# Graph layer with mean aggregation, edge attention and batch norms

A Trainium2 kernel in raw Bass, and a series of changes to it. Each change is traced through the code, then its result is given.

Each engine has its own instruction stream in a block, and explicit semaphores order the streams. `prepare` pads the edge lists and builds index tables; `aggregate` and `attend` then walk groups of 256 edges, with GpSimd gathering rows by indirect DMA, VectorE making one-hot matrices and TensorE using them to sum into PSUM. The SBUF buffer `sums` keeps, for each window of 128 nodes, 512 feature columns and 8 weight columns. `attended` divides each window by its weights, adds rows of `h1_d` and gathers column sums and sums of squares; `finish` scales each window by `A_bc`, adds the shifted `x1` and stores to `out`. Both run over four rotating SBUF buffers, and their semaphores `made` and `done` start at `NB`, which is 4, so that the first four loads need not wait.

## The inputs

The reference program's inputs, by name, type and shape:

~~~text
x: float32 [6250, 512]
src: int32 [100000]
dst: int32 [100000]
L0_gnn_W_l: float32 [512, 512]
L0_gnn_b_l: float32 [512]
L0_gnn_W_r: float32 [512, 512]
L0_gnn_gamma: float32 [512]
L0_gnn_beta: float32 [512]
L1_gnn_virt_h: float32 [1, 512]
L1_gnn_virt_edge_index: int32 [2, 1]
L1_gnn_Wq: float32 [512, 512]
L1_gnn_Wk: float32 [512, 512]
L1_gnn_Wv: float32 [512, 512]
L1_gnn_bn_gamma: float32 [512]
L1_gnn_bn_beta: float32 [512]
~~~

## The kernel

This version passes the check below. Parts that the changes do not touch are left out, as marked.

~~~python
from contextlib import ExitStack
import concourse.bass as bass
from concourse import mybir
F32 = mybir.dt.float32
F32R = mybir.dt.float32r
I32 = mybir.dt.int32
I16 = mybir.dt.int16
F16 = mybir.dt.float16
ALU = mybir.AluOpType
ACT = mybir.ActivationFunctionType
AX = mybir.AxisListType.X
ds = bass.ds
P = 128
EPS = 1e-5
HEADS = 8
def build(nc, x, src, dst, W_l, b_l, W_r, gamma0, beta0, Wq, Wk, Wv, gamma1, beta1, out):
    N, D = x.shape
    E = src.shape[0]
    DH = D // HEADS
    KC = D // P
    WINDOWS = -(-N // P)
    LAST = N - (WINDOWS - 1) * P
    WIDTH = D + HEADS
    G = 2
    GE = G * P
    GROUPS = -(-E // GE)
    U = 8
    H = 2
    ITERS = -(-(GROUPS + WINDOWS - 1) // U)
    STEPS = ITERS * U
    TCH = -(-(STEPS + U) // P)
    TS = TCH * P
    TAIL = (GROUPS + 1) * GE - E
    OUTSIDE = 1 << 14
    PAIRS = WINDOWS // 2
    NB = 4
    FOURS = WINDOWS // NB
    assert WINDOWS * WIDTH < 1 << 15 and N <= OUTSIDE and WINDOWS == 2 * PAIRS + 1 == NB * FOURS + 1 and TS <= 512 and GROUPS <= 512 and D == 512
    src_pad = nc.dram_tensor("src_pad", (GROUPS + 1, GE), I32).ap()
    dst_pad = nc.dram_tensor("dst_pad", (GROUPS + 1, GE), I32).ap()
    y_d = nc.dram_tensor("y_d", (WINDOWS * P, 2 * D), F16).ap()
    h1_d = nc.dram_tensor("h1_d", (WINDOWS * P, D), F32).ap()
    x1_d = nc.dram_tensor("x1_d", (WINDOWS * P, D), F32).ap()
    kv_d = nc.dram_tensor("kv_d", (WINDOWS * P, 2 * D), F32).ap()
    def sb(ctx, name, shape, dt=F32):
        return ctx.enter_context(nc.sbuf_tensor(name, shape, dt))
    def pb(ctx, name, shape):
        return ctx.enter_context(nc.psum_tensor(name, shape, F32))
    life = ExitStack()
    def sem(name):
        return life.enter_context(nc.semaphore(name))
    def sems(name, n):
        return [sem(f"{name}{k}") for k in range(n)]
    with life:
        sums = sb(life, "sums", [P, WINDOWS * WIDTH])
        src_t = sb(life, "src_t", [P, TS * G], I32)
        rel_t = sb(life, "rel_t", [P, TS * G])
        col_t = sb(life, "col_t", [1, TS], I16)
        par_t = sb(life, "par_t", [1, TS], I16)
        new_t = sb(life, "new_t", [1, TS], I16)
        zero = sb(life, "zero", [1, D], F32R)
        ident = sb(life, "ident", [P, P])
        ones = sb(life, "ones", [P, P])
        lane = sb(life, "lane", [P, P])
        early = ExitStack()
        win_t = sb(early, "win_t", [1, TS], I16)
        alone_count = sem("alone_count")
        def alone(eng):
            eng.sem_inc(alone_count, 1)
        def window(w, width=D):
            return sums[:, ds(w * WIDTH, width)]
        def nc_block():
            def run(program):
                with nc.Block() as block:
                    program(block)
            return run
        def prepare():
            with ExitStack() as ctx:
                fill = sb(ctx, "fill", [1, 2, TAIL], I32)
                first_i = sb(ctx, "first_i", [1, GROUPS], I32)
                first = sb(ctx, "first", [1, GROUPS])
                bound = sb(ctx, "bound", [P, 1])
                part = sb(ctx, "part", [P, 1])
                before = sb(ctx, "before", [P, GROUPS])
                cnt = sb(ctx, "cnt", [P, 1])
                pos = sb(ctx, "pos", [P, 1])
                step = sb(ctx, "step", [P, TS])
                passed = sb(ctx, "passed", [P, TS])
                grp = sb(ctx, "grp", [1, TS])
                grp_c = sb(ctx, "grp_c", [1, TS])
                neg = sb(ctx, "neg", [1, TS])
                win = sb(ctx, "win", [1, TS])
                grp_col = sb(ctx, "grp_col", [P, TCH], I32)
                win_col = sb(ctx, "win_col", [P, TCH])
                eidx = sb(ctx, "eidx", [P, 2, TCH, GE], I32)
                rel = sb(ctx, "rel", [P, TCH, GE])
                idf = sb(ctx, "idf", [P, TCH, GE])
                ps_f = pb(ctx, "ps_f", [P, 512])
                ps_b = pb(ctx, "ps_b", [P, 512])
                ps_c = pb(ctx, "ps_c", [P, 512])
                ps_t = [pb(ctx, f"ps_t{k}", [P, 512]) for k in range(2)]
                filled, padded, got_first = sem("filled"), sem("padded"), sem("got_first")
                made, const = sem("made"), sem("const")
                first_f, first_b, counted = sem("first_f"), sem("first_b"), sem("counted")
                summed_b, table_row, cols_ps, cols_sb = sem("summed_b"), sem("table_row"), sem("cols_ps"), sem("cols_sb")
                rows_got, masked, turned, stored = sem("rows_got"), sem("masked"), sem("turned"), sem("stored")
                chain = sem("chain")
                @nc_block()
                def _(block):
                    @block.sync
                    def _(sp):
                        sp.dma_start(first_i[:, :], dst[:].rearrange("(a e) -> a e", a=1)[:, 0:E:GE],
                                     allow_slow_non_contiguous=True).then_inc(got_first, 16)
                        for pad, given in ((src_pad, src), (dst_pad, dst)):
                            flat = pad.rearrange("a b -> (a b)")
                            sp.dma_start(flat[0:E].rearrange("(a b) -> a b", a=16),
                                         given[:].rearrange("(a b) -> a b", a=16)).then_inc(padded, 16)
                        sp.wait_ge(filled, 2)
                        for k, pad in enumerate((src_pad, dst_pad)):
                            flat = pad.rearrange("a b -> (a b)")
                            sp.dma_start(flat[E:E + TAIL].rearrange("(a b) -> a b", a=1),
                                         fill[:, k, :]).then_inc(padded, 16)
                    @block.gpsimd
                    def _(pool):
                        nc.gpsimd.memset(fill[:, 0, :], 0).then_inc(filled, 1)
                        nc.gpsimd.memset(fill[:, 1, :], WINDOWS * P).then_inc(filled, 1)
                        nc.gpsimd.memset(ident[:, :], 0.0).then_inc(made, 1)
                        nc.gpsimd.memset(ones[:, :], 1.0).then_inc(const, 1)
                        exact = dict(allow_small_or_imprecise_dtypes=True)
                        nc.gpsimd.iota(bound[:, :], pattern=[[0, 1]], base=P, channel_multiplier=P, **exact).then_inc(const, 1)
                        nc.gpsimd.iota(part[:, :], pattern=[[0, 1]], base=0, channel_multiplier=1, **exact).then_inc(const, 1)
                        nc.gpsimd.iota(step[:, :], pattern=[[1, TS]], base=0, channel_multiplier=0, **exact).then_inc(const, 1)
                        nc.gpsimd.iota(lane[:, :], pattern=[[1, P]], base=0, channel_multiplier=0, **exact).then_inc(const, 1)
                        pool.wait_ge(made, 1)
                        nc.gpsimd.affine_select(out=ident[:, :], in_=ident[:, :], compare_op=ALU.not_equal, fill=1.0,
                                                base=0, pattern=[[-1, P]], channel_multiplier=1).then_inc(const, 1)
                        pool.wait_ge(padded, 64)
                        pool.wait_ge(cols_sb, 1)
                        for c in range(TCH):
                            for k, pad in enumerate((src_pad, dst_pad)):
                                pool.indirect_dma_start(
                                    eidx[:, k, c, :], None, pad[:, :],
                                    bass.IndirectOffsetOnAxis(grp_col[:, c:c + 1], 0)).then_inc(rows_got, 16)
                    @block.tensor
                    def _(pe):
                        pe.wait_ge(const, 6)
                        pe.wait_ge(first_f, 1)
                        nc.tensor.matmul(ps_f[:, 0:GROUPS], ones[0:1, :], first[0:1, :], start=True, stop=True).then_inc(first_b, 1)
                        pe.wait_ge(counted, 1)
                        nc.tensor.matmul(ps_b[:, 0:TS], ones[0:WINDOWS - 1, :], passed[0:WINDOWS - 1, :],
                                         start=True, stop=True).then_inc(summed_b, 1)
                        pe.wait_ge(table_row, 1)
                        for k, row in enumerate((grp_c, win)):
                            for c in range(TCH):
                                last = nc.tensor.matmul(ps_c[:, 2 * (k * TCH + c):2 * (k * TCH + c) + 1],
                                                        row[0:1, c * P:(c + 1) * P], ones[0:1, 0:1], start=True, stop=True)
                        last.then_inc(cols_ps, 1)
                        for n, (table, c) in enumerate((t, c) for t in range(2) for c in range(TCH)):
                            if n < TCH:
                                pe.wait_ge(masked, c + 1)
                            if n >= 2:
                                pe.wait_ge(stored, n - 1)
                            given = (rel, idf)[table][:, c, :]
                            for g in range(G):
                                last = nc.tensor.transpose(ps_t[n % 2][:, g * P:(g + 1) * P],
                                                           given[:, g * P:(g + 1) * P], ident[:, :])
                            last.then_inc(turned, 1)
                    @block.vector
                    def _(dve):
                        done = [0]
                        def then(ins):
                            done[0] += 1
                            ins.then_inc(chain, 1)
                            dve.wait_ge(chain, done[0])
                        dve.wait_ge(const, 6)
                        dve.wait_ge(got_first, 16)
# ... lines 177 to 197 left out
                        dve.sem_inc(cols_sb, 1)
                        dve.wait_ge(rows_got, 16 * 2 * TCH)
                        for c in range(TCH):
                            then(nc.vector.tensor_scalar(rel[:, c, :], eidx[:, 1, c, :], win_col[:, c:c + 1], None, ALU.subtract))
                            nc.vector.tensor_copy(idf[:, c, :], eidx[:, 0, c, :]).then_inc(masked, 1)
                        for n, (table, c) in enumerate((t, c) for t in range(2) for c in range(TCH)):
                            dve.wait_ge(turned, n + 1)
                            to = (rel_t, src_t)[table][:, c * P * G:(c + 1) * P * G]
                            nc.vector.tensor_copy(to.rearrange("p (s g) -> p g s", g=G),
                                                  ps_t[n % 2][:, 0:GE].rearrange("p (g s) -> p g s", g=G)).then_inc(stored, 1)
        def dense(A_bc, C_bc):
            M = 3
            given = (Wq, Wk, Wv)
            with ExitStack() as ctx:
# ... lines 212 to 239 left out
                def later(w):
                    return not isinstance(w, int) or w >= 2
                def q_part(w, part):
                    return slots[:, ds(w * 2 * WIDTH + part * D, D)]
                @nc_block()
                def _(block):
                    @block.sync
                    def _(sp):
# ... lines 248 to 251 left out
                        def keep(w, par):
                            sp.wait_ge(h_made, w + 1)
                            sp.dma_start(x1_d[ds(w * P, P), :], x1[:, par, :]).then_inc(kept[par], 16)
                            sp.dma_start(h1_d[ds(w * P, P), :], h[:, par, :]).then_inc(kept[par], 16)
                        def store(w, par):
# ... lines 257 to 284 left out
                    def _(pool):
                        def shift(w, i, par):
                            pool.wait_ge(x_in[par], 16 * (i + 1))
                            nc.gpsimd.tensor_tensor(x_sb[:, par, :], x_sb[:, par, :], C_bc[:, :], ALU.add).then_inc(t_sum, 1)
                        with pool.Fori(0, PAIRS) as i:
                            for par in range(2):
                                shift(2 * i + par, i, par)
                        shift(WINDOWS - 1, PAIRS, 0)
                    @block.vector
                    def _(dve):
# ... lines 295 to 300 left out
                        dve.wait_ge(grown, 1)
                        nc.vector.tensor_scalar(grow[:, 0, :], norm2, -1.0, float(199 << 23), ALU.mult, ALU.add).then_inc(grown, 1)
                        nc.vector.tensor_scalar(grow[:, 1, :], norm2, float(52 << 23), None, ALU.add).then_inc(grown, 1)
                        dve.wait_ge(grown, 3)
                        for k in range(2):
                            dve.wait_ge(w_in[k], 16)
                            nc.vector.tensor_tensor(w_st[k][:, :, :], w_st[k][:, :, :],
                                                    grow[:, k, :].bitcast(F32).unsqueeze(1).to_broadcast([P, KC, D]),
                                                    ALU.mult).then_inc(w_grown, 1)
                        for k in range(M):
                            for c in range(KC):
                                part_low(k * KC + c, w_st[k % 2][:, c, :], w_lo[:, k, c, :], w_hi[:, k, c, :], w_high, w_split)
                        def statistics(w, i, par):
                            at = w * 6
                            def then(ins, k):
                                ins.then_inc(normal, 1)
                                dve.wait_ge(normal, at + k)
                            if later(w):
                                dve.wait_ge(kept[par], 32 * i)
# ... lines 320 to 325 left out
                            then(nc.vector.bn_aggr(mv[:, :], st[:, :]), 4)
                            nc.vector.tensor_scalar(sd[:, :], mv[:, 1:2], EPS, None, ALU.add).then_inc(var_ready, 1)
                            dve.wait_ge(dev_ready, w + 1)
                            if later(w):
# ... lines 330 to 334 left out
                        def split_h(w, par):
                            if later(w):
                                dve.wait_ge(made, M * (w - 1))
                            part_low(w, ps_t[par][:, :], hT_lo[:, par, :], hT_hi[:, par, :], high, split)
                        def read(w, i, par):
                            dve.wait_ge(made, M * w + 2)
                            if later(w):
                                dve.wait_ge(stored[par], 16 * i)
# ... lines 343 to 364 left out
                    def _(act):
                        act.wait_ge(w_in[0], 16)
                        for c in range(KC):
                            if c >= 2:
                                act.wait_ge(w_normed, c - 1)
                            nc.scalar.activation(x1[:, c % 2, :], w_st[0][:, c, :], ACT.Square).then_inc(w_squared, 1)
                        for k in range(M):
                            for c in range(KC):
# ... lines 373 to 377 left out
                        def norm(w, i, par):
# ... lines 379 to 384 left out
                            nc.scalar.activation(h[:, par, :], x1[:, par, :], ACT.Relu, bias=nb[:, par:par + 1],
                                                 scale=rs[:, par:par + 1]).then_inc(h_made, 1)
                        def high_h(w, par):
                            act.wait_ge(turned, w + 1)
# ... lines 389 to 683 left out
        def aggregate(w_r16, bias, S1, S2):
            with ExitStack() as ctx:
# ... lines 686 to 700 left out
                IN_FLUSH = 8
                @nc_block()
                def _(block):
                    @block.gpsimd
                    def _(pool):
                        for s in range(STEPS):
                            u = s % U
                            pool.wait_ge(ps_made, s + 1)
                            for g in range(G):
                                m = s * G + g
                                pool.indirect_dma_start(rows[:, u, g, :], None, y_d[0:N, :],
                                                        bass.IndirectOffsetOnAxis(src_t[:, m:m + 1], 0)).then_inc(rows_in[u], 16)
                    @block.vector
                    def _(dve):
# ... lines 715 to 719 left out
                        def one_hot(i, u):
                            s = i * U + u
                            dve.wait_ge(ps_made, s + 1)
                            nc.vector.tensor_tensor(hot[:, u, :, :], lane[:, :].unsqueeze(1).to_broadcast([P, G, P]),
                                                    rel_t[:, ds(s * G, G)].unsqueeze(2).to_broadcast([P, G, P]),
                                                    ALU.is_equal).then_inc(hot_made, 1)
                        def flush(w, at, par, n=P):
                            to = sums[:, ds(at, D)]
                            base = w * IN_FLUSH
                            nc.vector.tensor_scalar(rd[:, :], psc[:, ds(par, 1)], 1.0, None, ALU.max).then_inc(flushing, 1)
                            dve.wait_ge(flushing, base + 1)
                            nc.vector.reciprocal(rd[:, :], rd[:, :]).then_inc(flushing, 1)
                            nc.vector.scalar_tensor_tensor(zb[:, :], psz[:, ds(par, D)], 2.0 ** -15, bias[:, :],
                                                           ALU.mult, ALU.add).then_inc(flushing, 1)
                            dve.wait_ge(flushing, base + 3)
                            nc.vector.scalar_tensor_tensor(pre[:, :], pss[:, ds(par, D)], rd[:, 0:1], zb[:, :],
                                                           ALU.mult, ALU.add).then_inc(flushing, 1)
                            dve.wait_ge(flushing, base + 4)
                            dve.sem_inc(flushed, 1)
                            nc.vector.tensor_scalar(to, pre[:, :], 0.0, None, ALU.max).then_inc(flushing, 1)
                            dve.wait_ge(flushing, base + 5)
                            kept = sums[0:n, ds(at, D)]
                            nc.vector.tensor_tensor(S1[0:n, :], S1[0:n, :], kept, ALU.add).then_inc(flushing, 1)
                            nc.vector.tensor_tensor(sq[0:n, :], kept, kept, ALU.mult).then_inc(flushing, 1)
                            dve.wait_ge(flushing, base + 7)
                            nc.vector.tensor_tensor(S2[0:n, :], S2[0:n, :], sq[0:n, :], ALU.add).then_inc(flushing, 1)
                        def flush_before(s):
                            [new] = load_values(mybir.EngineType.DVE, new_t, s, 1, 1)
# ... lines 748 to 766 left out
                    def _(pe):
                        pe.sem_inc(ps_made, U)
                        def open_window(w, at, par):
                            pe.wait_ge(flushed, w + 1)
                            nc.tensor.matmul(pss[:, ds(par, D)], zero[0:1, 0:P], zero[0:1, :], start=True, stop=False, skip_group_check=True)
# ... lines 772 to 812 left out
        def batch_norm(tag, before, gamma, beta, after):
            with ExitStack() as ctx:
# ... lines 815 to 821 left out
                after(A_bc, C_bc)
        def coefficients(tag, gamma, beta, S1, S2, A_bc, C_bc, unscale=None):
            with ExitStack() as ctx:
                gb = sb(ctx, "gb" + tag, [1, 2, D])
# ... lines 826 to 830 left out
                def _(block):
                    @block.sync
                    def _(sp):
                        for k, v in enumerate((gamma, beta)):
                            sp.dma_start(gb[:, k, :], v[:].rearrange("(a n) -> a n", a=1)).then_inc(gb_in, 16)
                    @block.tensor
                    def _(pe):
                        nc.tensor.matmul(ps_s[0][:, :], ones[:, :], S1[:, :], start=True, stop=True).then_inc(tot, 1)
                        nc.tensor.matmul(ps_s[1][:, :], ones[:, :], S2[:, :], start=True, stop=True).then_inc(tot, 1)
                        pe.wait_ge(gb_in, 32)
                        for k in range(2):
                            nc.tensor.matmul(ps_s[2 + k][:, :], ones[0:1, :], gb[0:1, k, :], start=True, stop=True).then_inc(tot, 1)
                    @block.vector
                    def _(dve):
                        done = [0]
                        def then(ins):
                            done[0] += 1
                            ins.then_inc(chain, 1)
                            dve.wait_ge(chain, done[0])
                        dve.wait_ge(tot, 1)
                        then(nc.vector.tensor_scalar(mu[:, :], ps_s[0][:, :], 1.0 / N, None, ALU.mult))
                        then(nc.vector.tensor_tensor(var[:, :], mu[:, :], mu[:, :], ALU.mult))
                        dve.wait_ge(tot, 2)
                        then(nc.vector.scalar_tensor_tensor(var[:, :], ps_s[1][:, :], 1.0 / N, var[:, :], ALU.mult, ALU.subtract))
                        if unscale is not None:
                            then(nc.vector.tensor_tensor(var[:, :], var[:, :], unscale[:, :], ALU.mult))
                            then(nc.vector.tensor_tensor(var[:, :], var[:, :], unscale[:, :], ALU.mult))
                        nc.vector.tensor_scalar(var[:, :], var[:, :], 0.0, EPS, ALU.max, ALU.add).then_inc(var_ready, 1)
                        dve.wait_ge(dev_ready, 1)
                        then(nc.vector.reciprocal(var[:, :], var[:, :]))
                        dve.wait_ge(tot, 4)
                        then(nc.vector.tensor_tensor(A_bc[:, :], ps_s[2][:, :], var[:, :], ALU.mult))
                        if unscale is not None:
                            then(nc.vector.tensor_tensor(A_bc[:, :], A_bc[:, :], unscale[:, :], ALU.mult))
                        then(nc.vector.tensor_tensor(mu[:, :], mu[:, :], A_bc[:, :], ALU.mult))
                        then(nc.vector.tensor_tensor(C_bc[:, :], ps_s[3][:, :], mu[:, :], ALU.subtract))
                    @block.scalar
                    def _(act):
                        act.wait_ge(var_ready, 1)
                        nc.scalar.activation(var[:, :], var[:, :], ACT.Sqrt).then_inc(dev_ready, 1)
        def attend():
            HA = 5
            AHEAD = 4
            with ExitStack() as ctx:
# ... lines 875 to 897 left out
                def _(block):
                    def times(eng, at, first, last):
                        for t in range(first, 0):
                            at(-1, t + U)
                        for u in range(U):
                            at(0, u)
                        with eng.Fori(1, ITERS - 1) as i:
                            for u in range(U):
                                at(i, u)
                        for u in range(U):
                            at(ITERS - 1, u)
                        for t in range(STEPS, STEPS + last):
                            at(ITERS, t - STEPS)
                    @block.gpsimd
                    def _(pool):
                        for s in range(STEPS):
                            u = s % U
                            pool.wait_ge(ps_made, s + 1)
                            for g in range(G):
                                m = s * G + g
                                pool.indirect_dma_start(kv[:, u, g, :], None, kv_d[0:N, :],
                                                        bass.IndirectOffsetOnAxis(src_t[:, m:m + 1], 0)).then_inc(rows_in[u], 16)
                    @block.scalar
                    def _(act):
                        act.sem_inc(copied, 1)
                        def copy_hot(s, i, u):
                            act.wait_ge(turned, s + 1)
                            act.wait_ge(expanded, AHEAD + s - 1)
                            nc.scalar.copy(hotT[:, u % 2, :], ps_h[:, 0:G * P]).then_inc(copied, 1)
                        def weigh(s, i, u):
                            act.wait_ge(clipped, s + 1)
                            nc.scalar.activation(wgt[:, u, :], score[:, u, :], ACT.Exp).then_inc(weighed, 1)
                            act.wait_ge(weighed, s + 1)
                            act.wait_ge(ps_made, s + U - 3)
                            nc.scalar.copy(parts[:, u % 4, :, 0, :], wgt[:, u, :].rearrange("p (g h) -> p g h", g=G)).then_inc(high, 1)
                            for g in range(G):
                                for h in range(HA):
                                    v = kv[:, u, g, D + h * DH:D + (h + 1) * DH]
                                    last = nc.scalar.mul(v, v, wgt[:, u, g * HEADS + h:g * HEADS + h + 1])
                            last.then_inc(by_act, 1)
                        def at(i, u):
                            if step := steps(i, u, -1):
                                weigh(*step)
                            if step := steps(i, u, 2):
                                copy_hot(*step)
                        times(act, at, -2, 1)
                    @block.vector
                    def _(dve):
                        dve.sem_inc(multiplied, 2)
                        def one_hot(s, i, u):
                            dve.wait_ge(ps_made, s + 1)
                            nc.vector.tensor_tensor(hot[:, u, :, :], lane[:, :].unsqueeze(1).to_broadcast([P, G, P]),
                                                    rel_t[:, ds(s * G, G)].unsqueeze(2).to_broadcast([P, G, P]),
                                                    ALU.is_equal).then_inc(hot_made, 1)
                        def multiply(s, i, u):
                            dve.wait_ge(rows_in[u], 16 * G * (i + 1))
                            dve.wait_ge(expanded, AHEAD + s + 1)
                            k = kv[:, u, :, 0:D]
                            nc.vector.tensor_tensor(k, k, ps_q[u % 2][:, :].rearrange("p (g d) -> p g d", g=G), ALU.mult).then_inc(multiplied, 1)
                        def scale(s, i, u):
                            dve.wait_ge(weighed, s + 1)
                            v = kv[:, u, :, D + HA * DH:2 * D].rearrange("p g (h d) -> p g h d", d=DH)
                            w = wgt[:, u, :].rearrange("p (g h) -> p g h", g=G)[:, :, HA:HEADS]
                            nc.vector.tensor_tensor(v, v, w.unsqueeze(3).to_broadcast([P, G, HEADS - HA, DH]), ALU.mult)
                            dve.wait_ge(high, s + 1)
                            nc.vector.tensor_tensor(parts[:, u % 4, :, 1, :], wgt[:, u, :].rearrange("p (g h) -> p g h", g=G),
                                                    parts[:, u % 4, :, 0, :].bitcast(F32), ALU.subtract).then_inc(by_dve, 1)
                        def reduce(s, i, u):
                            dve.wait_ge(multiplied, s + 3)
                            nc.vector.tensor_reduce(score[:, u, :].rearrange("p (g h) -> p g h", g=G),
                                                    kv[:, u, :, 0:D].rearrange("p g (h d) -> p g h d", h=HEADS),
                                                    AX, ALU.add).then_inc(reduced, 1)
                        def clip(s, i, u):
                            dve.wait_ge(reduced, s + 1)
                            nc.vector.tensor_scalar(score[:, u, :], score[:, u, :], -5.0, 5.0, ALU.max, ALU.min).then_inc(clipped, 1)
                        def flush(at, par):
                            nc.vector.tensor_reduce(sums[:, ds(at + D, HEADS)], psc[:, 0:2 * HEADS].rearrange("p (t h) -> p h t", t=2),
                                                    AX, ALU.add)
                            nc.vector.tensor_copy(sums[:, ds(at, D)], pss[:, ds(par, D)])
                        def flush_ended(s, i, u):
                            if not isinstance(s, int) or s:
                                [new] = load_values(mybir.EngineType.DVE, new_t, s, 1, 1)
                                with dve.If(new):
                                    [at] = load_values(mybir.EngineType.DVE, col_t, s - 1, 1, (WINDOWS - 1) * WIDTH)
                                    [par] = load_values(mybir.EngineType.DVE, par_t, s - 1, 1, D)
                                    dve.wait_ge(ps_made, s + U)
                                    alone(dve)
                                    flush(at, par)
                        def at(i, u):
                            if step := steps(i, u, 0):
                                multiply(*step)
                            if step := steps(i, u, -1):
                                scale(*step)
                            if step := steps(i, u, 0):
                                reduce(*step)
                            if step := steps(i, u, 3):
                                one_hot(*step)
                            if step := steps(i, u, -1):
                                flush_ended(*step)
                            if step := steps(i, u, 0):
                                clip(*step)
                            elif not isinstance(i, int) or i == ITERS:
                                nc.vector.memset(score[0:1, 0, 0:1], 0.0).then_inc(clipped, 1)
                        times(dve, at, -3, 1)
                        dve.wait_ge(ps_made, U + STEPS)
                        flush((WINDOWS - 1) * WIDTH, (WINDOWS - 1) % 2 * D)
                    @block.tensor
                    def _(pe):
                        pe.sem_inc(ps_made, U)
                        pe.sem_inc(expanded, AHEAD)
                        def turn(s, i, u):
                            pe.wait_ge(hot_made, s + 1)
                            pe.wait_ge(copied, s + 1)
                            for g in range(G):
                                last = nc.tensor.transpose(ps_h[:, g * P:(g + 1) * P], hot[:, u, g, :].bitcast(F32), ident[:, :])
                            last.then_inc(turned, 1)
                        def expand(s, i, u):
                            [col] = load_values(mybir.EngineType.PE, col_t, s, 1, (WINDOWS - 1) * WIDTH)
                            pe.wait_ge(copied, s + 2)
                            pe.wait_ge(multiplied, s + 1)
                            for g in range(G):
                                for k in range(2):
# ... lines 1020 to 1022 left out
                        def total(s, i, u):
# ... lines 1024 to 1038 left out
                                                        start=False, stop=(g == G - 1), skip_group_check=True)
                            last.then_inc(ps_made, 1)
                        def at(i, u):
                            if step := steps(i, u, -2):
                                total(*step)
                            if step := steps(i, u, 2):
                                turn(*step)
                            if step := steps(i, u, 1):
                                expand(*step)
                        times(pe, at, -2, 2)
        def attended(S1, S2):
            with ExitStack() as ctx:
                h1 = sb(ctx, "h1b", [P, NB, D])
                sq = sb(ctx, "sq1", [P, NB, D])
                ps_1 = pb(ctx, "ps_1", [P, 512])
                zero2, h_in, inverse, weighted, made, squared, summed1, summed2 = (
                    sem("zeroed_S2"), sems("h_in2", NB), sem("inverse"), sem("weighted"), sem("h_made2"), sem("squared1"),
                    sem("summed1b"), sem("summed2b"))
                @nc_block()
                def _(block):
                    @block.sync
                    def _(sp):
                        def load(w, b):
                            sp.wait_ge(made, w + 1)
                            sp.dma_start(h1[:, b, :], h1_d[ds(w * P, P), :]).then_inc(h_in[b], 16)
                        with sp.Fori(0, FOURS) as i:
                            for b in range(NB):
                                load(NB * i + b, b)
                        load(WINDOWS - 1, 0)
                    @block.gpsimd
                    def _(pool):
                        nc.gpsimd.memset(S2[:, :], 0.0).then_inc(zero2, 1)
                        pool.wait_ge(zero2, 1)
                        def add_square(w, b, n=P):
                            pool.wait_ge(squared, w + 1)
                            nc.gpsimd.tensor_tensor(S2[0:n, :], S2[0:n, :], sq[0:n, b, :], ALU.add).then_inc(summed2, 1)
                            pool.wait_ge(summed2, w + 1)
                        with pool.Fori(0, FOURS) as i:
                            for b in range(NB):
                                add_square(NB * i + b, b)
                        add_square(WINDOWS - 1, 0, LAST)
                    @block.tensor
                    def _(pe):
                        column_sums(pe, ps_1, made, NB, summed1)
                    @block.scalar
                    def _(act):
                        def square(w, b):
                            act.wait_ge(made, w + NB + 1)
                            if not isinstance(w, int) or w >= NB:
                                act.wait_ge(summed2, w - NB + 1)
                            alone(act)
                            nc.scalar.activation(sq[:, b, :], window(w), ACT.Square).then_inc(squared, 1)
                        for w in range(NB):
                            square(w, w)
                        with act.Fori(1, FOURS) as i:
                            for b in range(NB):
                                square(NB * i + b, b)
                        square(WINDOWS - 1, 0)
                    @block.vector
                    def _(dve):
                        dve.sem_inc(made, NB)
                        weights = sums[:, :].rearrange("p (w c) -> p w c", c=WIDTH)[:, :, D:WIDTH]
                        nc.vector.tensor_scalar(weights, weights, 1e-6, None, ALU.add).then_inc(inverse, 1)
                        dve.wait_ge(inverse, 1)
                        nc.vector.reciprocal(weights, weights).then_inc(inverse, 1)
                        dve.wait_ge(inverse, 2)
                        def weight(w):
                            v = window(w).rearrange("p (h d) -> p h d", h=HEADS)
                            z = sums[:, ds(w * WIDTH + D, HEADS)].unsqueeze(2).to_broadcast([P, HEADS, DH])
                            nc.vector.tensor_tensor(v, v, z, ALU.mult).then_inc(weighted, 1)
                        def add_h1(w, i, b):
                            dve.wait_ge(h_in[b], 16 * (i + 1))
                            dve.wait_ge(weighted, w + 1)
                            nc.vector.tensor_tensor(window(w), window(w), h1[:, b, :], ALU.add).then_inc(made, 1)
                        weight(0)
                        with dve.Fori(0, FOURS) as i:
                            for b in range(NB):
                                weight(NB * i + b + 1)
                                add_h1(NB * i + b, i, b)
                        add_h1(WINDOWS - 1, FOURS, 0)
                        dve.wait_ge(summed1, WINDOWS)
                        share_of(S1, ps_1)
        def finish(A_bc, C_bc):
            with ExitStack() as ctx:
                x1 = sb(ctx, "x1b", [P, NB, D])
                o = sb(ctx, "o", [P, NB, D])
                x_in, shifted, scaled, done, stored = sems("x_in3", NB), sem("shifted"), sem("scaled1"), sem("done"), sems("stored_", NB)
                @nc_block()
                def _(block):
                    @block.sync
                    def _(sp):
                        def load(w, b):
                            sp.wait_ge(done, w + 1)
                            sp.dma_start(x1[:, b, :], x1_d[ds(w * P, P), :]).then_inc(x_in[b], 16)
                        with sp.Fori(0, FOURS) as i:
                            for b in range(NB):
                                load(NB * i + b, b)
                        load(WINDOWS - 1, 0)
                    @block.scalar
                    def _(act):
                        def store(w, b, n=P):
                            act.wait_ge(done, w + NB + 1)
                            act.dma_start(out[ds(w * P, n), :], o[0:n, b, :]).then_inc(stored[b], 16)
                        with act.Fori(0, FOURS) as i:
                            for b in range(NB):
                                store(NB * i + b, b)
                        store(WINDOWS - 1, 0, LAST)
                        for b in range(NB):
                            act.wait_ge(stored[b], 16 * (FOURS + (b == 0)))
                    @block.gpsimd
                    def _(pool):
                        def shift(w, i, b):
                            pool.wait_ge(x_in[b], 16 * (i + 1))
                            nc.gpsimd.tensor_tensor(x1[:, b, :], x1[:, b, :], C_bc[:, :], ALU.add).then_inc(shifted, 1)
                        with pool.Fori(0, FOURS) as i:
                            for b in range(NB):
                                shift(NB * i + b, i, b)
                        shift(WINDOWS - 1, FOURS, 0)
                    @block.vector
                    def _(dve):
                        dve.sem_inc(done, NB)
                        def scale(w):
                            nc.vector.tensor_tensor(window(w), window(w), A_bc[:, :], ALU.mult).then_inc(scaled, 1)
                        def add(w, i, b):
                            dve.wait_ge(shifted, w + 1)
                            dve.wait_ge(scaled, w + 1)
                            if not isinstance(i, int) or i:
                                dve.wait_ge(stored[b], 16 * i)
                            nc.vector.tensor_tensor(o[:, b, :], window(w), x1[:, b, :], ALU.add).then_inc(done, 1)
                        scale(0)
                        for w in range(NB):
                            scale(w + 1)
                            add(w, 0, w)
                        with dve.Fori(1, FOURS) as i:
                            for b in range(NB):
                                scale(NB * i + b + 1)
                                add(NB * i + b, i, b)
                        add(WINDOWS - 1, FOURS, 0)
        with early, ExitStack() as layer:
            prepare()
            A_bc = sb(layer, "A_bc0", [P, D])
            C_bc = sb(layer, "C_bc0", [P, D])
            with ExitStack() as front:
                w_r16 = sb(front, "w_r16", [P, 2, KC, D], F16)
                bias = sb(front, "bias", [P, D])
                unscale = sb(front, "unscale", [P, D])
                embed(w_r16, bias, unscale)
                S1 = sb(front, "S10", [P, D])
                S2 = sb(front, "S20", [P, D])
                aggregate(w_r16, bias, S1, S2)
                coefficients("0", gamma0, beta0, S1, S2, A_bc, C_bc, unscale)
# ... lines 1190 to 1192 left out
def kernel(**inputs):
# ... lines 1194 to 1200 left out
    for name in names:
        a = np.ascontiguousarray(inputs[name])
        arrays["in_" + name] = a
        args.append(nc.dram_tensor("in_" + name, a.shape, mybir.dt.from_np(a.dtype), kind="ExternalInput").ap())
    shape = inputs["x"].shape
    result = nc.dram_tensor("result", shape, F32, kind="ExternalOutput").ap()
# ... lines 1207 to 1210 left out
~~~

## The check

Each version is built for the chip and then run in the instruction-level simulator with its race detector on. The run must end, and the outputs must be finite and agree with the reference within bounds. A version can fail by a data race (a PSUM bank conflict among them), a semaphore race, a deadlock, NaN or inf, wrong values, a read of memory that it has not written, or a refusal by the build. The simulator fills memory that was never written with NaN and refuses most reads of bytes that still belong to an earlier tile.

## Change 1, to the kernel above

~~~diff
--- before.py
+++ after.py
@@ -1051,6 +1051,8 @@
                 h1 = sb(ctx, "h1b", [P, NB, D])
                 sq = sb(ctx, "sq1", [P, NB, D])
                 ps_1 = pb(ctx, "ps_1", [P, 512])
+                z = pb(ctx, "z_inv", [P, WINDOWS * HEADS])
+                ps_v = [pb(ctx, f"ps_v{k}", [P, D]) for k in range(2)]
                 zero2, h_in, inverse, weighted, made, squared, summed1, summed2 = (
                     sem("zeroed_S2"), sems("h_in2", NB), sem("inverse"), sem("weighted"), sem("h_made2"), sem("squared1"),
                     sem("summed1b"), sem("summed2b"))
@@ -1100,20 +1102,21 @@
                         weights = sums[:, :].rearrange("p (w c) -> p w c", c=WIDTH)[:, :, D:WIDTH]
                         nc.vector.tensor_scalar(weights, weights, 1e-6, None, ALU.add).then_inc(inverse, 1)
                         dve.wait_ge(inverse, 1)
-                        nc.vector.reciprocal(weights, weights).then_inc(inverse, 1)
+                        nc.vector.reciprocal(z[:, :].rearrange("p (w h) -> p w h", h=HEADS), weights).then_inc(inverse, 1)
                         dve.wait_ge(inverse, 2)
-                        def weight(w):
+                        def weight(w, par):
                             v = window(w).rearrange("p (h d) -> p h d", h=HEADS)
-                            z = sums[:, ds(w * WIDTH + D, HEADS)].unsqueeze(2).to_broadcast([P, HEADS, DH])
-                            nc.vector.tensor_tensor(v, v, z, ALU.mult).then_inc(weighted, 1)
+                            nc.vector.tensor_tensor(ps_v[par][:, :].rearrange("p (h d) -> p h d", h=HEADS), v,
+                                                    z[:, ds(w * HEADS, HEADS)].unsqueeze(2).to_broadcast([P, HEADS, DH]),
+                                                    ALU.mult).then_inc(weighted, 1)
                         def add_h1(w, i, b):
                             dve.wait_ge(h_in[b], 16 * (i + 1))
                             dve.wait_ge(weighted, w + 1)
-                            nc.vector.tensor_tensor(window(w), window(w), h1[:, b, :], ALU.add).then_inc(made, 1)
-                        weight(0)
+                            nc.vector.tensor_tensor(window(w), ps_v[b % 2][:, :], h1[:, b, :], ALU.add).then_inc(made, 1)
+                        weight(0, 0)
                         with dve.Fori(0, FOURS) as i:
                             for b in range(NB):
-                                weight(NB * i + b + 1)
+                                weight(NB * i + b + 1, (b + 1) % 2)
                                 add_h1(NB * i + b, i, b)
                         add_h1(WINDOWS - 1, FOURS, 0)
                         dve.wait_ge(summed1, WINDOWS)
@@ -1122,6 +1125,9 @@
             with ExitStack() as ctx:
                 x1 = sb(ctx, "x1b", [P, NB, D])
                 o = sb(ctx, "o", [P, NB, D])
+                A_ps = pb(ctx, "A_ps", [P, D])
+                ps_a = [pb(ctx, f"ps_a{k}", [P, D]) for k in range(2)]
+                A_in = sem("A_in")
                 x_in, shifted, scaled, done, stored = sems("x_in3", NB), sem("shifted"), sem("scaled1"), sem("done"), sems("stored_", NB)
                 @nc_block()
                 def _(block):
@@ -1157,21 +1163,23 @@
                     @block.vector
                     def _(dve):
                         dve.sem_inc(done, NB)
-                        def scale(w):
-                            nc.vector.tensor_tensor(window(w), window(w), A_bc[:, :], ALU.mult).then_inc(scaled, 1)
+                        nc.vector.tensor_copy(A_ps[:, :], A_bc[:, :]).then_inc(A_in, 1)
+                        dve.wait_ge(A_in, 1)
+                        def scale(w, par):
+                            nc.vector.tensor_tensor(ps_a[par][:, :], window(w), A_ps[:, :], ALU.mult).then_inc(scaled, 1)
                         def add(w, i, b):
                             dve.wait_ge(shifted, w + 1)
                             dve.wait_ge(scaled, w + 1)
                             if not isinstance(i, int) or i:
                                 dve.wait_ge(stored[b], 16 * i)
-                            nc.vector.tensor_tensor(o[:, b, :], window(w), x1[:, b, :], ALU.add).then_inc(done, 1)
-                        scale(0)
+                            nc.vector.tensor_tensor(o[:, b, :], ps_a[b % 2][:, :], x1[:, b, :], ALU.add).then_inc(done, 1)
+                        scale(0, 0)
                         for w in range(NB):
-                            scale(w + 1)
+                            scale(w + 1, (w + 1) % 2)
                             add(w, 0, w)
                         with dve.Fori(1, FOURS) as i:
                             for b in range(NB):
-                                scale(NB * i + b + 1)
+                                scale(NB * i + b + 1, (b + 1) % 2)
                                 add(NB * i + b, i, b)
                         add(WINDOWS - 1, FOURS, 0)
         with early, ExitStack() as layer:
~~~

The change has `attended` put reciprocals in PSUM `z` and products in two alternating `ps_v` buffers, and has `finish` copy `A_bc` to `A_ps` and write products to two `ps_a` buffers. Two things are to be checked: whether `add_h1` has read `ps_v[par]` before `weight` overwrites it two windows later, and whether `add` has read `ps_a[par]` before `scale` overwrites it two windows later.

`weight(0, 0)` writes `ps_v[0]`; the first trip then issues `weight(1, 1)`, `add_h1(0, i, 0)` and `weight(2, 0)`. `add_h1` reads `ps_v[b % 2]`, buffer 0, and `weight(2, 0)` writes buffer 0 straight behind it. `weight` holds no wait. The newest wait of DVE on its own work is `weighted` at 1, inside `add_h1(0, i, 0)`, and it covers DVE's work no further than `weight(0, 0)`. The wait on `h_in[0]` adds nothing: that load needs `made` at 1, and `dve.sem_inc(made, NB)` already gave 4. The Trainium skill's VectorE page says that the drain behind an op is no data-visibility fence, so issue order does not show the read as finished. The write races with it.

In `finish`, `scale(2, 0)` follows `add(0, 0, 0)`, which reads `ps_a[0]`, and `scale` holds no wait either; the newest one is `scaled` at 1. That is a second fault of the same kind. `finish` scales the windows that `attended` makes, so the race on `ps_v[0]` is met first.

Verdict: it fails with a data race.

Result: the version failed with a data race.

~~~text
RaceCondition: Single-core race (core 0)
WRITE(ps_v0) without proper synchronization with prior op READ(ps_v0) which is DVE instruction #4388, but this WRITE is only synchronized with DVE instructions through #4386.
Prior Instruction I-14009 : DVE TensorTensor out=[dt.float32@sums_set:R[DVE_tmp_14014][[25480, 128], [1, 512]]] in=[dt.float32@ps_v0_set:[[512, 128], [1, 512]], dt.float32@h1b_set:[[2048, 128], [1, 512]]] op=AluOpType.add  update:S[h_made2]++1
Current Instruction I-14016 : DVE TensorTensor out=[dt.float32@ps_v0_set:[[512, 128], [1, 512]]] in=[dt.float32@sums_set:R[DVE_tmp_14023][[25480, 128], [1, 512]], dt.float32@z_inv_set:R[DVE_tmp_14029][[392, 128], [1, 8], [0, 64]]] op=AluOpType.mult  update:S[weighted]++1
~~~

## Change 2, to the kernel above

~~~diff
--- before.py
+++ after.py
@@ -1122,6 +1122,9 @@
             with ExitStack() as ctx:
                 x1 = sb(ctx, "x1b", [P, NB, D])
                 o = sb(ctx, "o", [P, NB, D])
+                A_ps = pb(ctx, "A_ps", [P, D])
+                ps_a = [pb(ctx, f"ps_a{k}", [P, D]) for k in range(2)]
+                A_in = sem("A_in")
                 x_in, shifted, scaled, done, stored = sems("x_in3", NB), sem("shifted"), sem("scaled1"), sem("done"), sems("stored_", NB)
                 @nc_block()
                 def _(block):
@@ -1157,21 +1160,23 @@
                     @block.vector
                     def _(dve):
                         dve.sem_inc(done, NB)
-                        def scale(w):
-                            nc.vector.tensor_tensor(window(w), window(w), A_bc[:, :], ALU.mult).then_inc(scaled, 1)
+                        nc.vector.tensor_copy(A_ps[:, :], A_bc[:, :]).then_inc(A_in, 1)
+                        dve.wait_ge(A_in, 1)
+                        def scale(w, par):
+                            nc.vector.tensor_tensor(ps_a[par][:, :], window(w), A_ps[:, :], ALU.mult).then_inc(scaled, 1)
                         def add(w, i, b):
                             dve.wait_ge(shifted, w + 1)
                             dve.wait_ge(scaled, w + 1)
                             if not isinstance(i, int) or i:
                                 dve.wait_ge(stored[b], 16 * i)
-                            nc.vector.tensor_tensor(o[:, b, :], window(w), x1[:, b, :], ALU.add).then_inc(done, 1)
-                        scale(0)
+                            nc.vector.tensor_tensor(o[:, b, :], ps_a[b % 2][:, :], x1[:, b, :], ALU.add).then_inc(done, 1)
+                        scale(0, 0)
                         for w in range(NB):
-                            scale(w + 1)
+                            scale(w + 1, (w + 1) % 2)
                             add(w, 0, w)
                         with dve.Fori(1, FOURS) as i:
                             for b in range(NB):
-                                scale(NB * i + b + 1)
+                                scale(NB * i + b + 1, (b + 1) % 2)
                                 add(NB * i + b, i, b)
                         add(WINDOWS - 1, FOURS, 0)
         with early, ExitStack() as layer:
~~~

The change makes `finish` copy `A_bc` into PSUM `A_ps` and write each window's product to one of two alternating PSUM buffers `ps_a`, which `add` then reads. Two things are to be checked: whether `add` has finished reading `ps_a[par]` before `scale` overwrites it two windows later, and whether the `par` given to `scale` and the `b % 2` used by `add` name the same buffer for every window.

`scale(0, 0)` fills `ps_a[0]`. With w = 0 the first loop issues `scale(1, 1)` and `add(0, 0, 0)`; with w = 1 it issues `scale(2, 0)`. `add(0, 0, 0)` waits for `shifted` at 1 and `scaled` at 1, reads `ps_a[0]` and raises `done` from 4 to 5. `scale` contains no wait and no DVE line waits on `done`. `scaled` at 1 vouches for DVE's work no further than `scale(0, 0)`, issued before the read. `shifted` at 1 leads back to a load that needs `done` at 1, which `dve.sem_inc(done, NB)` already satisfied. Nothing therefore orders the write of `scale(2, 0)` behind the read of `ps_a[0]`, and the two race.

The indices agree. `scale` gets `(w + 1) % 2` for window w + 1 in the first loop and `(b + 1) % 2` for window `NB * i + b + 1` in the second; `NB` is even, so both are the window's parity. `add` uses `b % 2`, the same parity, and the last window has index 0 on both sides. The fault is one of order alone.

Verdict: it fails with a data race.

Result: the version failed with a data race.

~~~text
RaceCondition: Single-core race (core 0)
WRITE(ps_a0) without proper synchronization with prior op READ(ps_a0) which is DVE instruction #4496, but this WRITE is only synchronized with DVE instructions through #4494.
Prior Instruction I-14294 : DVE TensorTensor wait:S[scaled1]>=1 out=[dt.float32@o_set:[[2048, 128], [1, 512]]] in=[dt.float32@ps_a0_set:[[512, 128], [1, 512]], dt.float32@x1b_set:[[2048, 128], [1, 512]]] op=AluOpType.add  update:S[done]++1
Current Instruction I-14295 : DVE TensorTensor out=[dt.float32@ps_a0_set:[[512, 128], [1, 512]]] in=[dt.float32@sums_set+1040:[[25480, 128], [1, 512]], dt.float32@A_ps_set:[[512, 128], [1, 512]]] op=AluOpType.mult  update:S[scaled1]++1
~~~

## Change 3, to the kernel above

~~~diff
--- before.py
+++ after.py
@@ -1051,6 +1051,8 @@
                 h1 = sb(ctx, "h1b", [P, NB, D])
                 sq = sb(ctx, "sq1", [P, NB, D])
                 ps_1 = pb(ctx, "ps_1", [P, 512])
+                z = pb(ctx, "z_inv", [P, WINDOWS * HEADS])
+                ps_v = [pb(ctx, f"ps_v{k}", [P, D]) for k in range(NB)]
                 zero2, h_in, inverse, weighted, made, squared, summed1, summed2 = (
                     sem("zeroed_S2"), sems("h_in2", NB), sem("inverse"), sem("weighted"), sem("h_made2"), sem("squared1"),
                     sem("summed1b"), sem("summed2b"))
@@ -1100,20 +1102,21 @@
                         weights = sums[:, :].rearrange("p (w c) -> p w c", c=WIDTH)[:, :, D:WIDTH]
                         nc.vector.tensor_scalar(weights, weights, 1e-6, None, ALU.add).then_inc(inverse, 1)
                         dve.wait_ge(inverse, 1)
-                        nc.vector.reciprocal(weights, weights).then_inc(inverse, 1)
+                        nc.vector.reciprocal(z[:, :].rearrange("p (w h) -> p w h", h=HEADS), weights).then_inc(inverse, 1)
                         dve.wait_ge(inverse, 2)
-                        def weight(w):
+                        def weight(w, par):
                             v = window(w).rearrange("p (h d) -> p h d", h=HEADS)
-                            z = sums[:, ds(w * WIDTH + D, HEADS)].unsqueeze(2).to_broadcast([P, HEADS, DH])
-                            nc.vector.tensor_tensor(v, v, z, ALU.mult).then_inc(weighted, 1)
+                            nc.vector.tensor_tensor(ps_v[par][:, :].rearrange("p (h d) -> p h d", h=HEADS), v,
+                                                    z[:, ds(w * HEADS, HEADS)].unsqueeze(2).to_broadcast([P, HEADS, DH]),
+                                                    ALU.mult).then_inc(weighted, 1)
                         def add_h1(w, i, b):
                             dve.wait_ge(h_in[b], 16 * (i + 1))
                             dve.wait_ge(weighted, w + 1)
-                            nc.vector.tensor_tensor(window(w), window(w), h1[:, b, :], ALU.add).then_inc(made, 1)
-                        weight(0)
+                            nc.vector.tensor_tensor(window(w), ps_v[b][:, :], h1[:, b, :], ALU.add).then_inc(made, 1)
+                        weight(0, 0)
                         with dve.Fori(0, FOURS) as i:
                             for b in range(NB):
-                                weight(NB * i + b + 1)
+                                weight(NB * i + b + 1, (b + 1) % NB)
                                 add_h1(NB * i + b, i, b)
                         add_h1(WINDOWS - 1, FOURS, 0)
                         dve.wait_ge(summed1, WINDOWS)
@@ -1122,6 +1125,9 @@
             with ExitStack() as ctx:
                 x1 = sb(ctx, "x1b", [P, NB, D])
                 o = sb(ctx, "o", [P, NB, D])
+                A_ps = pb(ctx, "A_ps", [P, D])
+                ps_a = [pb(ctx, f"ps_a{k}", [P, D]) for k in range(NB)]
+                A_in = sem("A_in")
                 x_in, shifted, scaled, done, stored = sems("x_in3", NB), sem("shifted"), sem("scaled1"), sem("done"), sems("stored_", NB)
                 @nc_block()
                 def _(block):
@@ -1157,21 +1163,24 @@
                     @block.vector
                     def _(dve):
                         dve.sem_inc(done, NB)
-                        def scale(w):
-                            nc.vector.tensor_tensor(window(w), window(w), A_bc[:, :], ALU.mult).then_inc(scaled, 1)
+                        nc.vector.tensor_copy(A_ps[:, :], A_bc[:, :]).then_inc(A_in, 1)
+                        dve.wait_ge(A_in, 1)
+                        def scale(w, b):
+                            dve.wait_ge(done, w + 1)
+                            nc.vector.tensor_tensor(ps_a[b][:, :], window(w), A_ps[:, :], ALU.mult).then_inc(scaled, 1)
                         def add(w, i, b):
                             dve.wait_ge(shifted, w + 1)
                             dve.wait_ge(scaled, w + 1)
                             if not isinstance(i, int) or i:
                                 dve.wait_ge(stored[b], 16 * i)
-                            nc.vector.tensor_tensor(o[:, b, :], window(w), x1[:, b, :], ALU.add).then_inc(done, 1)
-                        scale(0)
+                            nc.vector.tensor_tensor(o[:, b, :], ps_a[b][:, :], x1[:, b, :], ALU.add).then_inc(done, 1)
+                        scale(0, 0)
                         for w in range(NB):
-                            scale(w + 1)
+                            scale(w + 1, (w + 1) % NB)
                             add(w, 0, w)
                         with dve.Fori(1, FOURS) as i:
                             for b in range(NB):
-                                scale(NB * i + b + 1)
+                                scale(NB * i + b + 1, (b + 1) % NB)
                                 add(NB * i + b, i, b)
                         add(WINDOWS - 1, FOURS, 0)
         with early, ExitStack() as layer:
~~~

The change has `attended` put reciprocals in PSUM `z` and products in `NB` rotating `ps_v` buffers, and has `finish` use `A_ps` and `NB` `ps_a` buffers with a wait on `done`. Two things are to be checked: whether `add_h1` has read `ps_v[par]` before `weight` overwrites it `NB` windows later, and whether the wait on `done` in `scale` covers the last read of `ps_a[b]` and can always be met.

Behind `weight(0, 0)`, DVE issues `weight` of window w + 1 and then `add_h1` of window w, for each w but the last, which has `add_h1` alone. The indices `(b + 1) % NB` and `b` both give window w the buffer w mod 4. `weight` of window w + 4 stands behind `add_h1` of window w + 2, which waited for `weighted` at w + 3, so `weight` of window w + 2 has completed. That one was queued behind `add_h1` of window w. The Trainium skill's PSUM page states that VectorE's queue is strict FIFO and that an engine's update fires on completion, so the buffer's read is over.

In `finish`, `done` starts at 4 and `add` of window v brings it to v + 5. `scale` of window w waits for w + 1, which means `add` of window w - 4, the last reader of that buffer. Windows 0 to 3 need at most 4, already given; later ones need an `add` queued ahead of them, since `scale` of window w follows `add` of window w - 2.

`attended` takes six banks and `finish` five, of eight.

Verdict: it passes the check.

Result: the version passed the check.

## Change 4, on top of change 3

~~~diff
--- before.py
+++ after.py
@@ -1052,7 +1052,7 @@
                 sq = sb(ctx, "sq1", [P, NB, D])
                 ps_1 = pb(ctx, "ps_1", [P, 512])
                 z = pb(ctx, "z_inv", [P, WINDOWS * HEADS])
-                ps_v = [pb(ctx, f"ps_v{k}", [P, D]) for k in range(NB)]
+                ps_v = [pb(ctx, f"ps_v{k}", [P, D]) for k in range(2)]
                 zero2, h_in, inverse, weighted, made, squared, summed1, summed2 = (
                     sem("zeroed_S2"), sems("h_in2", NB), sem("inverse"), sem("weighted"), sem("h_made2"), sem("squared1"),
                     sem("summed1b"), sem("summed2b"))
@@ -1104,19 +1104,20 @@
                         dve.wait_ge(inverse, 1)
                         nc.vector.reciprocal(z[:, :].rearrange("p (w h) -> p w h", h=HEADS), weights).then_inc(inverse, 1)
                         dve.wait_ge(inverse, 2)
-                        def weight(w, par):
+                        def weight(w, b):
+                            dve.wait_ge(made, w + 1)
                             v = window(w).rearrange("p (h d) -> p h d", h=HEADS)
-                            nc.vector.tensor_tensor(ps_v[par][:, :].rearrange("p (h d) -> p h d", h=HEADS), v,
+                            nc.vector.tensor_tensor(ps_v[b][:, :].rearrange("p (h d) -> p h d", h=HEADS), v,
                                                     z[:, ds(w * HEADS, HEADS)].unsqueeze(2).to_broadcast([P, HEADS, DH]),
                                                     ALU.mult).then_inc(weighted, 1)
                         def add_h1(w, i, b):
                             dve.wait_ge(h_in[b], 16 * (i + 1))
                             dve.wait_ge(weighted, w + 1)
-                            nc.vector.tensor_tensor(window(w), ps_v[b][:, :], h1[:, b, :], ALU.add).then_inc(made, 1)
+                            nc.vector.tensor_tensor(window(w), ps_v[b % 2][:, :], h1[:, b, :], ALU.add).then_inc(made, 1)
                         weight(0, 0)
                         with dve.Fori(0, FOURS) as i:
                             for b in range(NB):
-                                weight(NB * i + b + 1, (b + 1) % NB)
+                                weight(NB * i + b + 1, (b + 1) % 2)
                                 add_h1(NB * i + b, i, b)
                         add_h1(WINDOWS - 1, FOURS, 0)
                         dve.wait_ge(summed1, WINDOWS)
@@ -1126,7 +1127,7 @@
                 x1 = sb(ctx, "x1b", [P, NB, D])
                 o = sb(ctx, "o", [P, NB, D])
                 A_ps = pb(ctx, "A_ps", [P, D])
-                ps_a = [pb(ctx, f"ps_a{k}", [P, D]) for k in range(NB)]
+                ps_a = [pb(ctx, f"ps_a{k}", [P, D]) for k in range(2)]
                 A_in = sem("A_in")
                 x_in, shifted, scaled, done, stored = sems("x_in3", NB), sem("shifted"), sem("scaled1"), sem("done"), sems("stored_", NB)
                 @nc_block()
@@ -1165,22 +1166,21 @@
                         dve.sem_inc(done, NB)
                         nc.vector.tensor_copy(A_ps[:, :], A_bc[:, :]).then_inc(A_in, 1)
                         dve.wait_ge(A_in, 1)
-                        def scale(w, b):
-                            dve.wait_ge(done, w + 1)
-                            nc.vector.tensor_tensor(ps_a[b][:, :], window(w), A_ps[:, :], ALU.mult).then_inc(scaled, 1)
+                        def scale(w, par):
+                            nc.vector.tensor_tensor(ps_a[par][:, :], window(w), A_ps[:, :], ALU.mult).then_inc(scaled, 1)
                         def add(w, i, b):
                             dve.wait_ge(shifted, w + 1)
                             dve.wait_ge(scaled, w + 1)
                             if not isinstance(i, int) or i:
                                 dve.wait_ge(stored[b], 16 * i)
-                            nc.vector.tensor_tensor(o[:, b, :], ps_a[b][:, :], x1[:, b, :], ALU.add).then_inc(done, 1)
+                            nc.vector.tensor_tensor(o[:, b, :], ps_a[b % 2][:, :], x1[:, b, :], ALU.add).then_inc(done, 1)
                         scale(0, 0)
                         for w in range(NB):
-                            scale(w + 1, (w + 1) % NB)
+                            scale(w + 1, (w + 1) % 2)
                             add(w, 0, w)
                         with dve.Fori(1, FOURS) as i:
                             for b in range(NB):
-                                scale(NB * i + b + 1, (b + 1) % NB)
+                                scale(NB * i + b + 1, (b + 1) % 2)
                                 add(NB * i + b, i, b)
                         add(WINDOWS - 1, FOURS, 0)
         with early, ExitStack() as layer:
~~~

The change cuts `ps_v` and `ps_a` from `NB` buffers to two, adds a wait on `made` to `weight`, and removes the wait on `done` from `scale`. Two things are to be checked: whether `weight` overwrites `ps_v[b]` only after `add_h1` of two windows earlier has read it, and whether `scale` overwrites `ps_a[par]` only after `add` of two windows earlier has read it.

`dve.sem_inc(made, NB)` starts `made` at 4, and `add_h1` of window v brings it to v + 5. DVE issues `weight(0, 0)`, `weight(1, 1)`, `add_h1(0, i, 0)`, `weight(2, 0)`. The third reads `ps_v[0]` through `b % 2` and would raise `made` to 5; the fourth overwrites `ps_v[0]`. Its wait is `dve.wait_ge(made, w + 1)` with w = 2, so it asks for 3, which the starting 4 already meets. The remaining evidence is `weighted` at 1, taken before the read, and it covers DVE's work no further than `weight(0, 0)`. The distance of the wait is four windows, while the buffers turn over every two. The write therefore races with the read by `add_h1`.

In `finish`, `scale(2, 0)` overwrites `ps_a[0]` behind `add(0, 0, 0)`, its reader. `scale` now has no wait at all, and `scaled` at 1 was taken before that read. This is a second fault. `finish` works on the windows that `attended` produces, so the race on `ps_v[0]` comes first.

Verdict: it fails with a data race.

Result: the version failed with a data race.

~~~text
RaceCondition: Single-core race (core 0)
WRITE(ps_v0) without proper synchronization with prior op READ(ps_v0) which is DVE instruction #4388, but this WRITE is only synchronized with DVE instructions through #4386.
Prior Instruction I-14013 : DVE TensorTensor out=[dt.float32@sums_set:R[DVE_tmp_14018][[25480, 128], [1, 512]]] in=[dt.float32@ps_v0_set:[[512, 128], [1, 512]], dt.float32@h1b_set:[[2048, 128], [1, 512]]] op=AluOpType.add  update:S[h_made2]++1
Current Instruction I-14023 : DVE TensorTensor out=[dt.float32@ps_v0_set:[[512, 128], [1, 512]]] in=[dt.float32@sums_set:R[DVE_tmp_14028][[25480, 128], [1, 512]], dt.float32@z_inv_set:R[DVE_tmp_14034][[392, 128], [1, 8], [0, 64]]] op=AluOpType.mult  update:S[weighted]++1
~~~

## Change 5, on top of change 3

~~~diff
--- before.py
+++ after.py
@@ -1104,9 +1104,10 @@
                         dve.wait_ge(inverse, 1)
                         nc.vector.reciprocal(z[:, :].rearrange("p (w h) -> p w h", h=HEADS), weights).then_inc(inverse, 1)
                         dve.wait_ge(inverse, 2)
-                        def weight(w, par):
+                        def weight(w, b):
+                            dve.wait_ge(made, w + 1)
                             v = window(w).rearrange("p (h d) -> p h d", h=HEADS)
-                            nc.vector.tensor_tensor(ps_v[par][:, :].rearrange("p (h d) -> p h d", h=HEADS), v,
+                            nc.vector.tensor_tensor(ps_v[b][:, :].rearrange("p (h d) -> p h d", h=HEADS), v,
                                                     z[:, ds(w * HEADS, HEADS)].unsqueeze(2).to_broadcast([P, HEADS, DH]),
                                                     ALU.mult).then_inc(weighted, 1)
                         def add_h1(w, i, b):
@@ -1173,14 +1174,14 @@
                             dve.wait_ge(scaled, w + 1)
                             if not isinstance(i, int) or i:
                                 dve.wait_ge(stored[b], 16 * i)
-                            nc.vector.tensor_tensor(o[:, b, :], ps_a[b][:, :], x1[:, b, :], ALU.add).then_inc(done, 1)
+                            nc.vector.tensor_tensor(o[:, b, :], ps_a[b % 2][:, :], x1[:, b, :], ALU.add).then_inc(done, 1)
                         scale(0, 0)
                         for w in range(NB):
-                            scale(w + 1, (w + 1) % NB)
+                            scale(w + 1, (w + 1) % 2)
                             add(w, 0, w)
                         with dve.Fori(1, FOURS) as i:
                             for b in range(NB):
-                                scale(NB * i + b + 1, (b + 1) % NB)
+                                scale(NB * i + b + 1, (b + 1) % 2)
                                 add(NB * i + b, i, b)
                         add(WINDOWS - 1, FOURS, 0)
         with early, ExitStack() as layer:
~~~

The change adds a wait on `made` to `weight`, and makes `scale` and `add` use only the first two of the `NB` buffers `ps_a`, keeping the wait on `done`. Two things are to be checked: whether `scale` overwrites `ps_a[b]` only after `add` of two windows earlier has read it, and whether the wait on `made` in `weight` covers the last read of `ps_v[b]` and can always be met.

`dve.sem_inc(done, NB)` starts `done` at 4, and `add` of window v brings it to v + 5. DVE issues `scale(0, 0)`, `scale(1, 1)`, `add(0, 0, 0)`, `scale(2, 0)`. `add(0, 0, 0)` reads `ps_a[0]` and would raise `done` to 5. `scale(2, 0)` waits for `done` at 3, which the starting 4 already meets, and overwrites `ps_a[0]`. The wait inside `add(0, 0, 0)` for `scaled` at 1 precedes the read and covers DVE's work no further than `scale(0, 0)`. A wait that reaches back four windows cannot guard a buffer reused after two, although `ps_a` still has four members, so the write races with the read.

In `attended`, `made` also starts at 4 and `add_h1` of window v brings it to v + 5. `weight` of window w asks for w + 1, which means `add_h1` of window w - 4, the last reader of `ps_v[w mod 4]`. The first four windows are met by the starting count, and each later one by an `add_h1` queued ahead of it, since `weight` of window w follows `add_h1` of window w - 2. That place holds; the race in `finish` decides.

Verdict: it fails with a data race.

Result: the version failed with a data race.

~~~text
RaceCondition: Single-core race (core 0)
WRITE(ps_a0) without proper synchronization with prior op READ(ps_a0) which is DVE instruction #4496, but this WRITE is only synchronized with DVE instructions through #4494.
Prior Instruction I-14303 : DVE TensorTensor wait:S[scaled1]>=1 out=[dt.float32@o_set:[[2048, 128], [1, 512]]] in=[dt.float32@ps_a0_set:[[512, 128], [1, 512]], dt.float32@x1b_set:[[2048, 128], [1, 512]]] op=AluOpType.add  update:S[done]++1
Current Instruction I-14305 : DVE TensorTensor wait:S[done]>=3 out=[dt.float32@ps_a0_set:[[512, 128], [1, 512]]] in=[dt.float32@sums_set+1040:[[25480, 128], [1, 512]], dt.float32@A_ps_set:[[512, 128], [1, 512]]] op=AluOpType.mult  update:S[scaled1]++1
~~~
